# A change to a kernel

A Trainium2 kernel in raw Bass. Each change is traced through the code before it is run; then its result is given, and at the end why.

## The inputs

From the reference program:

~~~python
kernel_name = 'mk_rec_standalone_d1_rec_r8_6bdfae'
_drawn_inputs = setup_inputs
def setup_inputs(seed: int=0):
    np.random.seed(seed)
    _w = jnp.asarray
    def _rec_inputs():
        import jax
        import jax.numpy as jnp
        _rk = jax.random.key(seed)
        r_M = -0.00340659 + 1.00146 * jax.random.normal(jax.random.fold_in(_rk, 1), (512, 512), jnp.float32)
        r_mask = jax.random.bernoulli(jax.random.fold_in(_rk, 2), 0.8999, (1, 512, 6250))
        return (r_M, r_mask)
    r_M, r_mask = _rec_inputs()
    def _L0_rec_setup():
        import jax, jax.numpy as jnp
        import numpy as np
        HEADS = 8
        DIM_HEADS = 64
        LN_EPS = 1e-05
        def layer_norm(x):
            mu = jnp.mean(x, axis=-1, keepdims=True)
            var = jnp.var(x, axis=-1, keepdims=True)
            return (x - mu) / jnp.sqrt(var + LN_EPS)
        key = jax.random.key(seed)
        ks = jax.random.split(key, 12)
        e, n, M_dim, d = (256, 6250, 512, 256)
        inner = HEADS * DIM_HEADS
        s = lambda fan: 1.0 / np.sqrt(fan)
        return {'M': jax.random.normal(ks[0], (e, M_dim), jnp.float32), 'x': jax.random.normal(ks[1], (n, d), jnp.float32), 'mask': jax.random.bernoulli(ks[2], 0.9, (1, e, n)), 'Wq': jax.random.normal(ks[3], (inner, M_dim), jnp.float32) * s(M_dim), 'Wkv': jax.random.normal(ks[4], (2 * inner, d), jnp.float32) * s(d), 'bkv': jax.random.normal(ks[5], (2 * inner,), jnp.float32) * 0.01, 'Wo': jax.random.normal(ks[6], (M_dim, inner), jnp.float32) * s(inner), 'bo': jax.random.normal(ks[7], (M_dim,), jnp.float32) * 0.01, 'W1': jax.random.normal(ks[8], (4 * M_dim, M_dim), jnp.float32) * s(M_dim), 'b1': jax.random.normal(ks[9], (4 * M_dim,), jnp.float32) * 0.01, 'W2': jax.random.normal(ks[10], (M_dim, 4 * M_dim), jnp.float32) * s(4 * M_dim), 'b2': jax.random.normal(ks[11], (M_dim,), jnp.float32) * 0.01}
    _L0_rec_all = _L0_rec_setup()
    _L0_rec_in = {k: v for k, v in _L0_rec_all.items() if k in ('x', 'Wq', 'Wkv', 'bkv', 'Wo', 'bo', 'W1', 'b1', 'W2', 'b2')}
    del _L0_rec_all
    return {'r_M': r_M, 'r_mask': r_mask, 'L0_rec_x': _L0_rec_in['x'], 'L0_rec_Wq': _L0_rec_in['Wq'], 'L0_rec_Wkv': _L0_rec_in['Wkv'], 'L0_rec_bkv': _L0_rec_in['bkv'], 'L0_rec_Wo': _L0_rec_in['Wo'], 'L0_rec_bo': _L0_rec_in['bo'], 'L0_rec_W1': _L0_rec_in['W1'], 'L0_rec_b1': _L0_rec_in['b1'], 'L0_rec_W2': _L0_rec_in['W2'], 'L0_rec_b2': _L0_rec_in['b2']}
def setup_inputs(seed=0):
    import zlib
    import numpy as np
    out = dict(_drawn_inputs(seed))
    spreads = {}
    factors = {'L0_rec_bkv': 5.271, 'L0_rec_bo': 5.614, 'L0_rec_b1': 8.0, 'L0_rec_b2': 6.723}
    for name, (base, spread) in spreads.items():
        noise = np.random.default_rng([zlib.crc32(name.encode()), seed]).standard_normal(out[name].shape)
        drawn = base * np.exp(spread * noise) if base else spread * noise
        out[name] = jnp.asarray(drawn.astype(out[name].dtype))
    for name, factor in factors.items():
        out[name] = (out[name] * factor).astype(out[name].dtype)
    return out
~~~

## The kernel

This version passes the check below. Parts that the changes do not touch are left out, as marked.

~~~python
import math
from contextlib import ExitStack
import concourse.bass as bass
from concourse import mybir
from concourse.alu_op_type import AluOpType as ALU
ACT = mybir.ActivationFunctionType
F32 = mybir.dt.float32
F32R = mybir.dt.float32r
BF16 = mybir.dt.bfloat16
U8 = mybir.dt.uint8
P = 128
E = 512
N = 6250
D = 256
DM = 512
INNER = 512
HEADS = 8
DH = 64
FF = 2048
QT = E // P
PAIRS = HEADS // 2
U = 2 * QT
KT = 7
CHUNK = KT * P
CHUNKS = -(-N // CHUNK)
NPAD = CHUNKS * CHUNK
HALF = CHUNK // 2
TV = 2 * KT
FT = FF // P
DC = D // P
MC = DM // P
BIG = 2.0 ** 100
EPS = 1e-5
SCALE = DH ** -0.5
TERMS = ((0, 0), (0, 1), (1, 0))
RING = 3
TWICE = 3
KEYS_RING = 1
QUAD = 4
LANES = P // QUAD
PAIR_LANDED = 16 * QUAD * QUAD
ROUNDS = (
    ('S E0 E1 W0 W1 W2 W3 X M1 R0 I0',
     'S E0 V1 E1 Z K H L X B1',
     'S E0 E1 F W4 W5 W6 C A X M0 Q',
     'S E0 E1 V2 X B0'),
    ('S E0 E1 W0 W1 W2 W3 X M1',
     'S E0 V3 E1 Z K H L X B1',
     'S E0 E1 F W4 W5 W6 C A X M0',
     'S E0 E1 V4 X B0 I1'),
    ('S E0 V5 E1 W0 W1 X M1',
     'S E0 V6 E1 Z K H J0 L X B1',
     'S E0 E1 F W2 W3 W4 A X R1 M0',
     'S E0 E1 W5 W6 C X B0 J1'),
    ('S E0 E1 W0 W1 W2 W3 X M1',
     'S E0 E1 Z F K H L A X B1',
     'S E0 E1 W4 W5 W6 C X M0',
     'S E0 E1 N0 X B0'),
)
LAST = (
    ('S E0 V5 E1 W0 W1 X M1',
     'S E0 V6 E1 Z K H L X B1',
     'S E0 E1 F W2 W3 W4 A i0 X I2 M0',
     'S E0 E1 W5 v0 W6 d0 X D0 B0'),
    ('S E0 E1 W0 W1 W2 W3 i0 X M1',
     'S E0 E1 Z v0 W4 W5 W6 d0 X D0 B1 O0',
     'S E0 E1 w0 i1 X M0',
     'S E0 E1 w1 v1 X B0'),
)
FIRST = (
    ('S U2 E0 E1 X M1 R0',
     'S E0 E1 Z K H L X B1',
     'S U3 E0 E1 U4 X M0 Q',
     'S U5 E0 E1 U6 X B0'),
    ('S U7 V0 E0 V1 E1 X M1',
     'S E0 E1 Z K H L X B1',
     'S V2 E0 V3 E1 X M0',
     'S E0 V4 E1 X B0'),
)
def chunk_schedule(first, last):
    out = []
    for p in range(PAIRS):
        for t in range(QT):
            table = FIRST if first and p < len(FIRST) else LAST if last and p >= PAIRS - len(LAST) else ROUNDS
            for word in table[p % len(table)][t].split():
                kind, i = word[0], int(word[1:] or 0)
                step = (kind, p, i)
                if kind == "S":
                    step = (kind, p, t)
                elif kind == "E":
                    step = (kind, p, (t, i))
                elif kind == "X":
                    step = (kind, p, t - 1) if t else (kind, p - 1, QT - 1)
                elif kind == "V":
                    step = (kind, 0, i)
                elif kind == "N":
                    if last:
                        continue
                    step = ("V", 1, i)
                elif kind == "U":
                    step = (kind, 0, i)
                elif kind in "WC":
                    step = (kind, p - 2, i)
                elif kind == "w":
                    step = (kind, p - 1, i)
                elif kind in "ivdD":
                    step = (kind, p - 2 + i, (0, 1))
                elif kind in "FA":
                    step = (kind, p - 3, i)
                elif kind in "KHL":
                    step = (kind, p + 1, i)
                elif kind in "MB":
                    step = (kind, p - i, i)
                elif kind == "Z":
                    step = (kind, p - 1, i)
                if first and step[1] < 0 or last and (kind in "JRQ" or step[1] == PAIRS) or not last and kind in "IO":
                    continue
                out.append(step)
    if last:
        a, b = PAIRS - 2, PAIRS - 1
        out.extend([("X", b, 3), ("M", b, 1), ("d", a, (0, 1)), ("B", b, 1), ("D", a, (0, 1)), ("Z", b, 0), ("O", b, 1), ("I", b, 3)])
        out.extend([*(("Y", 0, t) for t in range(QT)), ("i", b, 0), ("v", b, 0), ("w", b, 0), ("d", b, (0,)), ("D", b, (0,))])
        out.extend([*(("Y", 1, t) for t in range(QT)), ("c", 0, 0), ("c", 1, 0), ("c", 2, 0), ("Y", 2, 0), ("Y", 2, 1), ("w", b, 1)])
        out.extend([("l", 0, 0), ("s", 0, 0), ("l", 1, 0), ("d", b, (1,)), ("s", 1, 0), ("D", b, (1,)), ("e", 0, 0), ("m", 0, 0)])
        out.extend([("m", 1, 0), ("Y", 2, 2), ("Y", 2, 3), ("l", 2, 0), ("s", 2, 0), ("e", 1, 0), ("l", 3, 0), ("s", 3, 0), ("e", 2, 0)])
        out.extend([("u", 0, 0), ("u", 1, 0), ("r", 0, 0), ("r", 1, 0), ("m", 2, 0), ("m", 3, 0), ("u", 0, 1), ("u", 1, 1)])
        out.extend([("r", 2, 0), ("r", 3, 0)])
    return out
def build(nc, x, mask, mt, mn, wq, wk, wv, bk, bv, wo, bo, w1, b1, w2, b2, out):
    with ExitStack() as ctx:
        def sb(name, shape, dt, where=ctx):
            return where.enter_context(nc.sbuf_tensor(name, shape, dt))
        def psum(name, shape):
            return ctx.enter_context(nc.psum_tensor(name, shape, F32))
        def sem(name):
            return ctx.enter_context(nc.semaphore(name))
        slot = psum("slot", [P, RING, 2, 512])
        tail = psum("tail", [P, 2, 512])
        tp, outT = tail[:, 0], tail[:, 1]
        ident = sb("ident", [P, P], F32)
        q2 = [sb("q2_hi", [P, PAIRS, E], F32R), sb("q2_lo", [P, PAIRS, E], F32R)]
        acc = sb("acc", [P, PAIRS, QT, P], F32)
        bk_sb = sb("bk_sb", [P, PAIRS], F32)
        bv_sb = sb("bv_sb", [P, PAIRS], F32)
        b1_sb = sb("b1_sb", [P, FT], F32)
        negmax_old = sb("negmax_old", [P, PAIRS, U], F32)
        negmax = sb("negmax", [P, PAIRS, U], F32)
        drop = sb("drop", [P, PAIRS, U], F32)
        alpha = sb("alpha", [P, PAIRS, U], F32)
        psumrow = sb("psumrow", [P, PAIRS, U], F32)
        total = sb("total", [P, PAIRS, U], F32)
        inv = sb("inv", [P, PAIRS, U], F32)
        minus_half = sb("minus_half", [P, 1], F32)
        att = ctx.enter_context(ExitStack())
        wk2 = [sb("wk_hi", [P, DC, INNER], F32R, att), sb("wk_lo", [P, DC, INNER], F32R, att)]
        wv2 = [sb("wv_hi", [P, DC, INNER], F32R, att), sb("wv_lo", [P, DC, INNER], F32R, att)]
        x2 = [sb("x_hi", [P, DC, CHUNK], F32R, att), sb("x_lo", [P, DC, CHUNK], F32R, att)]
        k_raw = sb("k_raw", [P, CHUNK], F32, att)
        kst = [sb("k_hi", [P, 2, CHUNK], F32R, att), sb("k_lo", [P, 2, CHUNK], F32R, att)]
        lower = sb("lower", [P, QT, CHUNK], BF16, att)
        x_raw = sb("x_raw", [P, DC, HALF], F32, att)
        mask_raw = sb("mask_raw", [P, QT, CHUNK], U8, att)
        val = sb("val", [P, KT + TWICE, INNER], F32, att)
        outT_sb = sb("outT_sb", [P, E], F32, att)
        late = att.enter_context(ExitStack())
        x_late = sb("x_late", [P, DC, HALF], F32, late)
        late.close()
        prob = sb("prob", [P, 2, 2, CHUNK], F32, att)
        st = sb("st", [P, 2, QUAD, 2 * KT, 2 * LANES], F32, att)
        moved = att.enter_context(ExitStack())
        pt = sb("pt", [P, 4, QUAD, 2 * KT, 2 * LANES], F32, moved)
        moved.close()
        pre = att.enter_context(ExitStack())
        mt_raw = sb("mt_raw", [P, MC, E], F32, pre)
        wq_raw0 = sb("wq_raw0", [P, MC, P], F32, pre)
        wq_raw = sb("wq_raw", [P, MC, INNER - P], F32, pre)
        wk_raw0 = sb("wk_raw0", [P, DC, P], F32, pre)
        wk_raw = sb("wk_raw", [P, DC, INNER - P], F32, pre)
        wv_raw = sb("wv_raw", [P, DC, INNER], F32, pre)
        wq0 = [sb("wq0_hi", [P, MC, P], F32R, pre), sb("wq0_lo", [P, MC, P], F32R, pre)]
        mt2 = [sb("mt_hi", [P, MC, E], F32R, pre), sb("mt_lo", [P, MC, E], F32R, pre)]
        wq2 = [sb("wq_hi", [P, MC, INNER - P], F32R, pre), sb("wq_lo", [P, MC, INNER - P], F32R, pre)]
        pre.close()
        width = (("wk", DC * INNER * 2 * 4), ("wv", DC * INNER * 2 * 4), ("x2", DC * CHUNK * 2 * 4), ("k_raw", CHUNK * 4),
                 ("kst", 2 * CHUNK * 2 * 4), ("lower", QT * CHUNK * 2), ("x_raw", DC * HALF * 4), ("mask", QT * CHUNK),
                 ("val", (KT + TWICE) * INNER * 4), ("outT", E * 4), ("prob", 4 * CHUNK * 4), ("st0", QUAD * TV * 2 * LANES * 4),
                 ("st1", QUAD * TV * 2 * LANES * 4), ("pt", 0))
        at, start = {}, 0
        for name, size in width:
            at[name], start = start, start + size
        att.close()
        taken = [0]
        def late(name, shape, dt):
            taken[0] += 4 * math.prod(shape[1:])
            return sb(name, shape, dt)
        def up_to(place):
            if at[place] > taken[0]:
                sb(f"kept_{place}", [P, at[place] - taken[0]], U8)
            taken[0] = at[place]
        with ExitStack() as same:
            wo_raw = sb("wo_raw", [P, PAIRS, DM], F32, same)
        wo_lo = late("wo_lo", [P, PAIRS, DM], F32R)
        ao2 = [late("ao_hi", [P, PAIRS, E], F32R), late("ao_lo", [P, PAIRS, E], F32R)]
        wo2 = [late("wo_hi", [P, PAIRS, DM], F32R), wo_lo]
        w1_raw = late("w1_raw", [P, 2, MC, P], F32)
        w2_raw = late("w2_raw", [P, 2, DM], F32)
        b2_sb = late("b2_sb", [P, DM], F32)
        up_to("x_raw")
        m_res = late("m_res", [P, QT, DM], F32)
        invT_sb = late("invT_sb", [P, E], F32)
        bo_sb = late("bo_sb", [P, DM], F32)
        up_to("prob")
        w12 = [late("w1_hi", [P, 2, MC, P], F32R), late("w1_lo", [P, 2, MC, P], F32R)]
        w2_hi = late("w2_hi", [P, 2, DM], F32R)
        stats = late("stats", [P, QT, 6], F32)
        meanvar = late("meanvar", [P, QT, 2], F32)
        var_eps = late("var_eps", [P, QT], F32)
        rstd = late("rstd", [P, QT], F32)
        shift = late("shift", [P, QT], F32)
        up_to("st0")
        hid = late("hid", [P, 2, E], F32)
        hid2 = [late("hid_hi", [P, 2, E], F32R), late("hid_lo", [P, 2, E], F32R)]
        up_to("st1")
        hid2_end = [late("hid_end_hi", [P, E], F32R), late("hid_end_lo", [P, E], F32R)]
        w22_end = [late("w2_end_hi", [P, DM], F32R), late("w2_end_lo", [P, DM], F32R)]
        up_to("pt")
        norm = late("norm", [P, QT, DM], F32)
        mT2 = [late("mT_hi", [P, MC, E], F32R), late("mT_lo", [P, MC, E], F32R)]
        w22 = [w2_hi, late("w2_lo", [P, 2, DM], F32R)]
        wv_in = sem("wv_in")
        mt_in, wq_in, wk_in, x0_in = [[sem(f"{name}_in{i}") for i in range(2)] for name in ("mt", "wq", "wk", "x0")]
        x_in, mask_in, bk_in, bias_in = sem("x_in"), sem("mask_in"), sem("bk_in"), sem("bias_in")
        wo_in, mres_in = sem("wo_in"), sem("mres_in")
        w1_in, w2_in = [sem("w1_in0"), sem("w1_in1")], [sem("w2_in0"), sem("w2_in1")]
        out_done = sem("out_done")
        zeroed, ident_ready = sem("zeroed"), sem("ident_ready")
        mt_hi, wq_hi, wk_hi, wv_hi = sem("mt_hi_s"), sem("wq_hi_s"), sem("wk_hi_s"), sem("wv_hi_s")
        mt_lo, wq_lo, wk_lo, wv_lo = sem("mt_lo_s"), sem("wq_lo_s"), sem("wk_lo_s"), sem("wv_lo_s")
        xhi_ready, xlo_ready = sem("xhi_ready"), sem("xlo_ready")
        filled = [sem(f"filled{j}") for j in range(RING)]
        drained = [sem(f"drained{j}") for j in range(RING)]
        q_filled, q_copied = sem("q_filled"), sem("q_copied")
        qhi_done, qlo_done, khi_done = sem("qhi_done"), sem("qlo_done"), sem("khi_done")
        k0_hi, klo_done = sem("k0_hi"), sem("klo_done")
        lower_ready = sem("lower_ready")
        exp_done = sem("exp_done")
        xposed = sem("xposed")
        landed = [sem(f"landed{b}") for b in range(4)]
        v_filled, v_copied = sem("v_filled"), sem("v_copied")
        f_filled, acc_added = sem("f_filled"), sem("acc_added")
        pv_done = sem("pv_done")
        outT_copied = sem("outT_copied")
        acc_scaled = sem("acc_scaled")
        drop_ready, alpha_ready = sem("drop_ready"), sem("alpha_ready")
        total_scaled, stats_kept = sem("total_scaled"), sem("stats_kept")
        inv_ready, stayed = sem("inv_ready"), sem("stayed")
        aohi, aolo = sem("aohi_s"), sem("aolo_s")
        wohi, wolo, mres_ready = sem("wohi_s"), sem("wolo_s"), sem("mres_ready")
        proj_done, m_ready, ln_step, mres2 = sem("proj_done"), sem("m_ready"), sem("ln_step"), sem("mres2")
        mT_filled, mThi, mTlo = sem("mT_filled"), sem("mThi_s"), sem("mTlo_s")
        w1hi, w1lo, w2hi, w2lo = sem("w1hi_s"), sem("w1lo_s"), sem("w2hi_s"), sem("w2lo_s")
        hid_filled, hidhi, hid_f32, hidlo = sem("hid_filled"), sem("hidhi_s"), sem("hid_f32"), sem("hidlo_s")
        shift_ready, var_kept = sem("shift_ready"), sem("var_kept")
        var_ready, rstd_ready = sem("var_ready"), sem("rstd_ready")
        invT_filled, invT_copied, half_done, half_scaled = sem("invT_filled"), sem("invT_copied"), sem("half_done"), sem("half_scaled")
        down_done, z_ready = sem("down_done"), sem("z_ready")
        def in_register(eng, value):
            return value if isinstance(value, int) else eng.to_reg(value)
        def rows(half):
            return slice(DH * half, DH * half + DH)
        def x_taken(c):
            return 2 * c + 2
        def val_at(kt, parity):
            return kt if kt < TWICE and parity else TWICE + kt
        first_q = slot[:, 1, 0]
        def q_bank(p):
            return tp if p == 2 else outT
        def v_in_outT(c, p, i):
            return isinstance(c, int) and c == 0 and p == 0 and i in (1, 3)
        def pair_no(c, p):
            return c * PAIRS + p
        def is_past(n, bound):
            return not isinstance(n, int) or n >= bound
        def unit_use(c, p, t, h):
            at = 2 * t + h + (1 if t >= 2 else 0)
            before = 3 * pair_no(c, p) + at // RING + (1 if at % RING == 0 else 0)
            if isinstance(c, int) and c == CHUNKS - 1 and p == PAIRS - 1 and t >= 2 and at % RING == KEYS_RING:
                before -= 1
            return at % RING, before
        def keys_use(n):
            return 3 * (n - 1) + 1
        def move_buf(p, g):
            return 2 * (p % 2) + g
        def moved_in_place(c, p):
            return c == CHUNKS - 1 and p == PAIRS - 1
        def turns(c, p):
            return ((1, 2), (3,)) if moved_in_place(c, p) else ((0, 1, 2), (3,))
        def landed_by(c, p):
            return PAIR_LANDED * moves(c, p) - (16 * QUAD if moved_in_place(c, p) else 0)
        def moves(c, p):
            return 2 * c + p // 2 + 1
        def chunks(eng, body):
            for c in range(CHUNKS):
                body(c, chunk_schedule(c == 0, c == CHUNKS - 1), c % 2)
        def hidden_tiles(eng, body):
            for j in range(2):
                body(0, j)
            with eng.Fori(2, FT - 3, 2) as i:
                for j in range(2):
                    body(i, j)
            for j in range(2):
                body(FT - 2, j)
        def is_last(n):
            return isinstance(n, int) and n == FT - 1
        def hid_split(n, j, part):
            return hid2_end[part][:] if is_last(n) else hid2[part][:, j]
        def w2_split(n, j, part):
            return w22_end[part][:] if is_last(n) else w22[part][:, j]
        def per_head(stat, p):
            v = stat[:, p, :].rearrange("p (h t) -> p t h", h=2)
            return v.unsqueeze(3).to_broadcast([P, QT, 2, DH])
        def head(p, h):
            start = P * (p % PAIRS) + DH * h
            return slice(start, start + DH)
        def m_bank(t):
            bank = (outT, slot[:, 2, 1], tp, outT)[t]
            return bank.rearrange("p (k n) -> p k n", k=MC)
        def out_bank(p):
            return tp if p == PAIRS - 1 else outT
        def row_bank(p):
            return slot[:, 2, 0] if p == PAIRS - 1 else tp
        def halves_of(parts):
            return slice(parts[0] * E // 2, (parts[-1] + 1) * E // 2)
        def by_quadrant(t, order):
            return t.rearrange(f"p ({order}) -> p a t i", a=QUAD, t=2, i=LANES)
        def splits(p, parts):
            return p + parts[0] + 1
        def scaled(p, parts):
            return 2 * p + parts[-1] + 1
        def by_head(t):
            return t.rearrange("p t (h d) -> p t h d", h=2)
        def key_half(p, b, part):
            return kst[part][:, p % 2, b * HALF:b * HALF + HALF]
        block = ctx.enter_context(nc.Block())
        @block.sync
        def _(sp):
# ... lines 347 to 358 left out
            sp.dma_start(wv_raw[:], wv).then_inc(wv_in, 16)
            sp.dma_start(bv_sb[:], bv).then_inc(bias_in, 16)
            sp.dma_start(b1_sb[:], b1).then_inc(bias_in, 16)
            def body(c, sched, parity):
                for kind, p, i in sched:
                    if kind == "M":
                        n, buf = pair_no(c, p), move_buf(p, i)
                        read = in_register(sp, KT * (n - 1)) if is_past(n, 2) else None
                        written = in_register(sp, 2 * (QT * n + 2 * i + 2))
                        sp.wait_ge(wv_lo, 1)
                        if isinstance(n, int) and n == 0:
                            sp.wait_ge(wk_lo, 2)
                        if isinstance(n, int) and n < 2:
                            sp.wait_ge(q_filled, PAIRS if n else 1)
                        if read is not None:
                            sp.wait_ge(pv_done, read)
                        sp.wait_ge(xposed, written)
                        for turn in turns(c, p)[0]:
                            for a in (0, 2, 1, 3):
                                b = (a + turn) % QUAD
                                sp.dma_start(pt[LANES * b:LANES * b + LANES, buf, a],
                                             st[LANES * a:LANES * a + LANES, i, b]).then_inc(landed[buf], 16)
                    if kind == "R":
                        taken = in_register(sp, x_taken(c) + i)
                        sp.wait_ge(zeroed, 2)
                        sp.wait_ge(xhi_ready, taken)
                        sp.wait_ge(xlo_ready, taken)
                        src = x[c + 1] if isinstance(c, int) else x[bass.ds(c + 1, 1)].rearrange("a p k n -> (a p) k n")
                        sp.dma_start(x_raw[:], src[:, :, i * HALF:i * HALF + HALF]).then_inc(x_in, 16)
                    if kind == "Q":
                        lowered = in_register(sp, (c + 1) * QT)
                        sp.wait_ge(zeroed, 2)
                        sp.wait_ge(lower_ready, lowered)
                        src = mask[c + 1] if isinstance(c, int) else mask[bass.ds(c + 1, 1)].rearrange("a p k n -> (a p) k n")
                        sp.dma_start(mask_raw[:], src).then_inc(mask_in, 16)
                    if kind == "I" and i == 0:
                        sp.wait_ge(xlo_ready, 2 * CHUNKS)
                        sp.wait_ge(lower_ready, CHUNKS * QT)
                        sp.dma_start(m_res[:, :QT - 1], mn[:, :QT - 1]).then_inc(mres_in, 16)
                    if kind == "I" and i == 1:
                        sp.wait_ge(pv_done, KT * PAIRS * (CHUNKS - 1))
                        sp.dma_start(m_res[:, QT - 1:], mn[:, QT - 1:]).then_inc(mres_in, 16)
                        sp.dma_start(bo_sb[:], bo.to_broadcast([P, DM])).then_inc(mres_in, 16)
                    if kind == "I" and i == 2:
                        sp.wait_ge(filled[KEYS_RING], keys_use(pair_no(c, PAIRS - 1)) + 1)
                        sp.dma_start(wo_raw[:], wo).then_inc(wo_in, 16)
                    if kind == "I" and i == 3:
                        sp.wait_ge(klo_done, PAIRS * CHUNKS - 1)
                        for j, used in unit_use(c, p, QT - 1, 0), unit_use(c, p, QT - 1, 1):
                            sp.wait_ge(filled[j], used + 1)
                        for j in range(2):
                            sp.dma_start(w1_raw[:, j], w1[j]).then_inc(w1_in[j], 16)
                            sp.dma_start(w2_raw[:, j], w2[j]).then_inc(w2_in[j], 16)
                        sp.dma_start(b2_sb[:], b2.to_broadcast([P, DM])).then_inc(bias_in, 16)
            chunks(sp, body)
            with sp.Fori(2, FT - 1, 2) as i:
                for j in range(2):
                    for taken in (w1hi, w1lo, w2hi, w2lo):
                        sp.wait_ge(taken, i - 1 + j)
                    sp.dma_start(w1_raw[:, j], w1[bass.ds(i + j, 1)].rearrange("a p k n -> (a p) k n")).then_inc(w1_in[j], 16)
                    sp.dma_start(w2_raw[:, j], w2[bass.ds(i + j, 1)].rearrange("a p n -> (a p) n")).then_inc(w2_in[j], 16)
            for t in range(QT):
                sp.wait_ge(z_ready, t + 1)
                sp.dma_start(out[t], norm[:, t]).then_inc(out_done, 16)
            sp.wait_ge(out_done, 16 * QT)
        @block.gpsimd
        def _(pool):
            nc.gpsimd.memset(ident[:], 0.0).then_inc(zeroed, 1)
            nc.gpsimd.memset(total[:], 0.0)
            nc.gpsimd.memset(minus_half[:], -0.5)
            nc.gpsimd.memset(acc[:], 0.0)
            nc.gpsimd.memset(negmax_old[:], 3e38).then_inc(zeroed, 1)
            pool.wait_ge(zeroed, 2)
            nc.gpsimd.affine_select(out=ident[:], in_=ident[:], compare_op=ALU.not_equal, fill=1.0, base=0,
                                    pattern=[[-1, P]], channel_multiplier=1).then_inc(ident_ready, 1)
            def lower_tile(t):
                nc.gpsimd.tensor_scalar(lower[:, t], mask_raw[:, t], -1.0, -BIG, ALU.add, ALU.mult).then_inc(lower_ready, 1)
            pool.wait_ge(mask_in, 16)
            for t in range(2):
                lower_tile(t)
            pool.wait_ge(wk_hi, 2)
            nc.gpsimd.tensor_tensor(wk2[1][:, :, P:], wk_raw[:], wk2[0][:, :, P:], ALU.subtract).then_inc(wk_lo, 1)
            for t in range(2, QT):
                lower_tile(t)
            def body(c, sched, parity):
                final = isinstance(c, int) and c == CHUNKS - 1
                if final:
                    pool.wait_ge(lower_ready, CHUNKS * QT)
                    nc.gpsimd.memset(lower[:, :, N - c * CHUNK:], 2 * BIG).then_inc(lower_ready, 1)
                for kind, p, i in sched:
                    if kind == "Z":
                        n, own = pair_no(c, p), p % PAIRS
                        pool.wait_ge(exp_done, U * (n + 1))
                        nc.gpsimd.tensor_tensor(drop[:, own], negmax[:, own], negmax_old[:, own], ALU.subtract).then_inc(drop_ready, 1)
                        read = in_register(pool, n + 1)
                        pool.wait_ge(zeroed, 2)
                        pool.wait_ge(drop_ready, read)
                        nc.gpsimd.tensor_copy(negmax_old[:, own], negmax[:, own]).then_inc(stats_kept, 1)
                        pool.wait_ge(alpha_ready, n + 1)
                        nc.gpsimd.tensor_tensor(total[:, own], total[:, own], alpha[:, own], ALU.mult).then_inc(total_scaled, 1)
                        pool.wait_ge(total_scaled, n + 1)
                        nc.gpsimd.tensor_tensor(total[:, own], total[:, own], psumrow[:, own], ALU.add).then_inc(stats_kept, 1)
                        if is_past(n, PAIRS):
                            pool.wait_ge(acc_added, n - PAIRS + 1)
                        nc.gpsimd.tensor_tensor(by_head(acc[:, own]), by_head(acc[:, own]), per_head(alpha, own), ALU.mult).then_inc(acc_scaled, 1)
                    if kind == "U" and i % 2 == 1:
                        own = i // 2
                        pool.wait_ge(q_copied, own)
                        nc.gpsimd.tensor_copy(q2[0][:, own], outT_sb[:]).then_inc(qhi_done, 1)
                        pool.wait_ge(qhi_done, own + 1)
                        nc.gpsimd.tensor_tensor(q2[1][:, own], outT_sb[:], q2[0][:, own], ALU.subtract).then_inc(qlo_done, 1)
                        if own == 1:
                            pool.wait_ge(wv_hi, 1)
                            nc.gpsimd.tensor_tensor(wv2[1][:], wv_raw[:], wv2[0][:], ALU.subtract).then_inc(wv_lo, 1)
                    if kind == "L":
                        copied, done = in_register(pool, keys_use(pair_no(c, p)) + 1), in_register(pool, pair_no(c, p))
                        pool.wait_ge(zeroed, 2)
                        pool.wait_ge(drained[KEYS_RING], copied)
                        nc.gpsimd.tensor_copy(kst[0][:, p % 2], k_raw[:]).then_inc(khi_done, 1)
                        pool.wait_ge(zeroed, 2)
                        pool.wait_ge(khi_done, done)
                        nc.gpsimd.tensor_tensor(kst[1][:, p % 2], k_raw[:], kst[0][:, p % 2], ALU.subtract).then_inc(klo_done, 1)
                    if kind == "J":
                        half = slice(i * HALF, i * HALF + HALF)
                        read, made = in_register(pool, keys_use(pair_no(c, PAIRS - 1)) + 1), in_register(pool, KT * (c + 1))
                        loaded, taken = in_register(pool, 16 * (2 * c + i + 1)), in_register(pool, x_taken(c) + i + 1)
                        pool.wait_ge(zeroed, 2)
                        if i == 0:
                            pool.wait_ge(v_filled, made)
                            pool.wait_ge(filled[KEYS_RING], read)
                        pool.wait_ge(x_in, loaded)
                        nc.gpsimd.tensor_copy(x2[0][:, :, half], x_raw[:]).then_inc(xhi_ready, 1)
                        pool.wait_ge(xhi_ready, taken)
                        nc.gpsimd.tensor_tensor(x2[1][:, :, half], x_raw[:], x2[0][:, :, half], ALU.subtract).then_inc(xlo_ready, 1)
                    if kind == "S" and p == PAIRS - 1 and not final:
                        j, before = unit_use(c, p, i, 1)
                        read, loaded = in_register(pool, before + 1), in_register(pool, 16 * (c + 2))
                        pool.wait_ge(zeroed, 2)
                        if i == 0:
                            pool.wait_ge(mask_in, loaded)
                        pool.wait_ge(drained[j], read)
                        lower_tile(i)
                    if kind == "O" and i == 0:
                        pool.wait_ge(wo_in, 16)
                        pool.wait_ge(v_filled, KT * CHUNKS)
                        nc.gpsimd.tensor_copy(wo2[0][:], wo_raw[:]).then_inc(wohi, 1)
                        pool.wait_ge(wohi, 1)
                        nc.gpsimd.tensor_tensor(wo2[1][:], wo_raw[:], wo2[0][:], ALU.subtract).then_inc(wolo, 1)
                    if kind == "O" and i == 1:
                        pool.wait_ge(mres_in, 16 * 3)
                        nc.gpsimd.tensor_tensor(m_res[:], m_res[:], bo_sb[:].unsqueeze(1).to_broadcast([P, QT, DM]), ALU.add).then_inc(mres_ready, 1)
                    if kind == "M" and moved_in_place(c, p):
                        n = pair_no(c, p)
                        pool.wait_ge(pv_done, KT * (n - 1))
                        pool.wait_ge(xposed, 2 * (QT * n + 2 * i + 2))
                        for a in range(QUAD):
                            own = slice(LANES * a, LANES * a + LANES)
                            nc.gpsimd.tensor_copy(pt[own, move_buf(p, i), a], st[own, i, a]).then_inc(stayed, 1)
                            pool.wait_ge(stayed, QUAD * i + a + 1)
                    if kind == "l":
                        inv_deviation(p, 0)
                    if kind == "r":
                        pool.wait_ge(bias_in, 16 * 3)
                        pool.wait_ge(m_ready, p + 1)
                        nc.gpsimd.tensor_tensor(m_res[:, p], norm[:, p], b2_sb[:], ALU.add).then_inc(mres2, 1)
            def inv_deviation(t, before):
                pool.wait_ge(var_ready, before + t + 1)
                nc.gpsimd.tensor_scalar(var_eps[:, t:t + 1], meanvar[:, t, 1:2], EPS, None, ALU.add).then_inc(var_kept, 1)
                pool.wait_ge(var_kept, before + t + 1)
                nc.gpsimd.tensor_tensor(rstd[:, t:t + 1], var_eps[:, t:t + 1], minus_half[:], ALU.pow).then_inc(rstd_ready, 1)
                pool.wait_ge(rstd_ready, before + t + 1)
                nc.gpsimd.tensor_scalar(shift[:, t:t + 1], meanvar[:, t, 0:1], rstd[:, t:t + 1], -1.0, ALU.mult, ALU.mult).then_inc(shift_ready, 1)
            chunks(pool, body)
            def hidden_lo(i, j):
                pool.wait_ge(hidhi, i + j + 1)
                nc.gpsimd.tensor_tensor(hid_split(i + j, j, 1), hid[:, j], hid_split(i + j, j, 0), ALU.subtract).then_inc(hidlo, 1)
            hidden_tiles(pool, hidden_lo)
            for t in range(QT):
                inv_deviation(t, QT)
        @block.scalar
        def _(act):
            def keys_hi(p, j):
                nc.scalar.activation(kst[0][:, p % 2].rearrange("p (b n) -> p b n", b=2), slot[:, j, :, :HALF],
                                     ACT.Identity, bias=bk_sb[:, p:p + 1]).then_inc(k0_hi, 1)
            act.wait_ge(wk_in[0], 16)
            nc.scalar.copy(wk2[0][:, :, :P], wk_raw0[:]).then_inc(wk_hi, 1)
            for b in range(2):
                cols = slice(b * HALF, b * HALF + HALF)
                act.wait_ge(x0_in[b], 16)
                nc.scalar.copy(x2[0][:, :, cols], (x_raw, x_late)[b][:]).then_inc(xhi_ready, 1)
            act.wait_ge(wq_in[0], 16)
            nc.scalar.copy(wq0[0][:], wq_raw0[:]).then_inc(wq_hi, 1)
            for i in range(2):
                part = slice(i * MC // 2, (i + 1) * MC // 2)
                act.wait_ge(mt_in[i], 16)
                nc.scalar.copy(mt2[0][:, part], mt_raw[:, part]).then_inc(mt_hi, 1)
            act.wait_ge(bk_in, 16)
            act.wait_ge(filled[0], 1)
            keys_hi(0, 0)
            act.wait_ge(wq_in[1], 16)
            nc.scalar.copy(wq2[0][:], wq_raw[:]).then_inc(wq_hi, 1)
            act.wait_ge(q_filled, 1)
            nc.scalar.activation(q2[0][:, 0], first_q, ACT.Identity, scale=-SCALE).then_inc(qhi_done, 1)
            act.wait_ge(wk_in[1], 16)
            nc.scalar.copy(wk2[0][:, :, P:], wk_raw[:]).then_inc(wk_hi, 1)
            def body(c, sched, parity):
                for kind, p, i in sched:
                    n = pair_no(c, p)
                    if kind == "E":
                        t, h = i
                        j, before = unit_use(c, p, t, h)
                        act.wait_ge(drained[j], before + 1)
                        unit, u = prob[:, t % 2, h], QT * h + t
                        nc.scalar.activation(unit, unit, ACT.Exp, bias=negmax[:, p, u:u + 1], scale=-1.0,
                                             accum_out=psumrow[:, p, u:u + 1]).then_inc(exp_done, 1)
                    if kind == "V":
                        own = c + p
                        act.wait_ge(v_filled, KT * own + i + 1)
                        if i < TWICE and is_past(own, 2):
                            act.wait_ge(pv_done, KT * (PAIRS * (own - 1) - 1) + i + 1)
                        if i >= TWICE and is_past(own, 1):
                            act.wait_ge(pv_done, KT * (PAIRS * own - 1) + i + 1)
                        nc.scalar.copy(val[:, val_at(i, parity ^ p)], outT if v_in_outT(c, p, i) else tp).then_inc(v_copied, 1)
                    if kind == "U" and i % 2 == 1:
                        own = i // 2
                        act.wait_ge(q_filled, own + 1)
                        if own >= 2:
                            act.wait_ge(qlo_done, own)
                        nc.scalar.activation(outT_sb[:], q_bank(own), ACT.Identity, scale=-SCALE).then_inc(q_copied, 1)
                        if own == 1:
                            act.wait_ge(wv_in, 16)
                            nc.scalar.copy(wv2[0][:], wv_raw[:]).then_inc(wv_hi, 1)
                    if kind == "H":
                        act.wait_ge(filled[KEYS_RING], keys_use(n) + 1)
                        if is_past(n, 2):
                            act.wait_ge(klo_done, n - 1)
                        nc.scalar.activation(k_raw[:].rearrange("p (b n) -> p b n", b=2), slot[:, KEYS_RING, :, :HALF],
                                             ACT.Identity, bias=bk_sb[:, p % PAIRS:p % PAIRS + 1]).then_inc(drained[KEYS_RING], 1)
                    if kind == "C":
                        act.wait_ge(pv_done, KT * (n + 1))
                        if isinstance(n, int) and n == 0:
                            act.wait_ge(qlo_done, PAIRS)
                        if is_past(n, 1):
                            act.wait_ge(f_filled, n)
                        nc.scalar.copy(outT_sb[:].rearrange("p (g t a i) -> p g a t i", g=2, a=QUAD, t=2),
                                       outT.rearrange("p (g a t i) -> p g a t i", g=2, a=QUAD, t=2)).then_inc(outT_copied, 1)
                    if kind == "B":
                        buf = move_buf(p, i)
                        read = in_register(act, KT * (n - 1)) if is_past(n, 2) else None
                        written = in_register(act, 2 * (QT * n + 2 * i + 2))
                        act.wait_ge(zeroed, 2)
                        if isinstance(n, int) and n == 0:
                            act.wait_ge(wv_lo, 1)
                            act.wait_ge(wk_lo, 2)
                        if isinstance(n, int) and n < 2:
                            act.wait_ge(q_filled, PAIRS if n else 1)
                        if read is not None:
                            act.wait_ge(pv_done, read)
                        act.wait_ge(xposed, written)
                        for turn in turns(c, p)[1]:
                            for a in (0, 2, 1, 3):
                                b = (a + turn) % QUAD
                                act.dma_start(pt[LANES * b:LANES * b + LANES, buf, a],
                                              st[LANES * a:LANES * a + LANES, i, b]).then_inc(landed[buf], 16)
                    if kind == "Z":
                        act.wait_ge(drop_ready, n + 1)
                        nc.scalar.activation(alpha[:, p % PAIRS], drop[:, p % PAIRS], ACT.Exp).then_inc(alpha_ready, 1)
                    if kind == "v":
                        act.wait_ge(invT_filled, p + 1)
                        if p > 0:
                            act.wait_ge(half_scaled, 2 * p)
                        nc.scalar.copy(invT_sb[:], row_bank(p)).then_inc(invT_copied, 1)
                    if kind == "d":
                        act.wait_ge(half_scaled, scaled(p, i))
                        nc.scalar.activation(ao2[0][:, p, halves_of(i)], outT_sb[:, halves_of(i)], ACT.Identity,
                                             bias=bv_sb[:, p:p + 1]).then_inc(aohi, 1)
                    if kind == "c" and p < 2:
                        up_weights_hi(p, p)
                    if kind == "c" and p == 2:
                        down_weights_hi(0, 0)
                    if kind == "s":
                        layer_scale(p, 0, m_ready)
                    if kind == "m":
                        act.wait_ge(mT_filled, p + 1)
                        nc.scalar.copy(mT2[0][:, :, P * p:P * p + P], m_bank(p)).then_inc(mThi, 1)
            def up_weights_hi(n, j):
                act.wait_ge(w1_in[j], (n - j) * 8 + 16)
                nc.scalar.copy(w12[0][:, j], w1_raw[:, j]).then_inc(w1hi, 1)
            def down_weights_hi(n, j):
                act.wait_ge(w2_in[j], (n - j) * 8 + 16)
                nc.scalar.copy(w2_split(n, j, 0), w2_raw[:, j]).then_inc(w2hi, 1)
            def layer_scale(t, before, done):
                act.wait_ge(shift_ready, before + t + 1)
                nc.scalar.activation(norm[:, t], norm[:, t], ACT.Identity, scale=rstd[:, t:t + 1], bias=shift[:, t:t + 1]).then_inc(done, 1)
            chunks(act, body)
            def hidden_f32(i, j):
                n = i + j
                act.wait_ge(hid_filled, n + 1)
                if not isinstance(n, int) or n >= 2:
                    act.wait_ge(hidlo, n - 1)
                nc.scalar.activation(hid[:, j], slot[:, 2, j], ACT.Relu, bias=b1_sb[:, bass.ds(n, 1)]).then_inc(hid_f32, 1)
                if not isinstance(n, int) or n + 2 < FT:
                    up_weights_hi(n + 2, j)
                if not isinstance(n, int) or n + 1 < FT:
                    if not isinstance(n, int) or 0 < n < FT - 2:
                        act.wait_ge(down_done, n)
                    down_weights_hi(n + 1, 1 - j)
# ... lines 666 to 669 left out
        def _(dve):
            def keys_lo(p, j):
                nc.vector.scalar_tensor_tensor(
                    out=kst[1][:, p % 2].rearrange("p (b n) -> p b n", b=2), in0=slot[:, j, :, :HALF], scalar=bk_sb[:, p:p + 1],
                    in1=kst[0][:, p % 2].rearrange("p (b n) -> p b n", b=2), op0=ALU.add, op1=ALU.subtract).then_inc(drained[j], 1)
# ... lines 675 to 695 left out
            def body(c, sched, parity):
                final = isinstance(c, int) and c == CHUNKS - 1
                for kind, p, i in sched:
                    n = pair_no(c, p)
                    if kind == "S":
                        masks = taken = None
                        if p == 0 and (i == 0 or not final):
                            masks = in_register(dve, CHUNKS * QT + 1 if final else c * QT + i + 1)
                        if i == 0 and is_past(n, PAIRS):
                            taken = in_register(dve, 2 * (n - PAIRS + 1))
# ... lines 706 to 758 left out
                    if kind == "l":
                        if p == 0:
                            dve.wait_ge(mres_ready, 1)
                            dve.wait_ge(xposed, 2 * QT * PAIRS * CHUNKS)
                        dve.wait_ge(proj_done, p + 1)
                        layer_norm(p, slot[:, p // 2, p % 2], 0)
# ... lines 765 to 772 left out
            def layer_norm(t, src, before):
                nc.vector.tensor_tensor(norm[:, t], src, m_res[:, t], ALU.add).then_inc(ln_step, 1)
                dve.wait_ge(ln_step, 2 * (before + t) + 1)
                nc.vector.bn_stats(stats[:, t], norm[:, t]).then_inc(ln_step, 1)
                dve.wait_ge(ln_step, 2 * (before + t) + 2)
                nc.vector.bn_aggr(meanvar[:, t], stats[:, t]).then_inc(var_ready, 1)
            def up_weights_lo(n, j):
                dve.wait_ge(w1hi, n + 1)
                nc.vector.tensor_tensor(w12[1][:, j], w1_raw[:, j], w12[0][:, j], ALU.subtract).then_inc(w1lo, 1)
            def down_weights_lo(n, j):
                dve.wait_ge(w2hi, n + 1)
                nc.vector.tensor_tensor(w2_split(n, j, 1), w2_raw[:, j], w2_split(n, j, 0), ALU.subtract).then_inc(w2lo, 1)
            chunks(dve, body)
            def hidden_hi(i, j):
                n = i + j
                dve.wait_ge(hid_f32, n + 1)
                nc.vector.tensor_copy(hid_split(n, j, 0), hid[:, j]).then_inc(hidhi, 1)
                if not isinstance(n, int) or n + 2 < FT:
                    up_weights_lo(n + 2, j)
                if not isinstance(n, int) or n + 1 < FT:
                    down_weights_lo(n + 1, 1 - j)
# ... lines 794 to 799 left out
        def _(pe):
            def products(dst, stationary, moving, terms):
                for n, (a, b, k) in enumerate(terms):
                    last = nc.tensor.matmul(dst, stationary(a, k), moving(b, k), start=(n == 0), stop=(n == len(terms) - 1))
                return last
            def split(width):
                return [(a, b, k) for a, b in TERMS for k in range(width)]
            def keys_half(p, j, b):
                return products(slot[:, j, b, :HALF], lambda a, k: wk2[a][:, k, P * p:P * p + P],
                                lambda m, k: x2[m][:, k, b * HALF:b * HALF + HALF], split(DC))
# ... lines 810 to 826 left out
            def project(t, start, end):
                terms = [(a, b, k) for k in range(start, end) for a, b in TERMS]
                for n, (a, b, k) in enumerate(terms):
                    last = nc.tensor.matmul(slot[:, t // 2, t % 2], ao2[a][:, k, P * t:P * t + P], wo2[b][:, k],
                                            start=(start == 0 and n == 0), stop=(end == PAIRS and n == len(terms) - 1))
                return last
            def bank_plan(c, sched):
                plan, last = {}, None
                for step in sched:
                    if step[0] in "VF" and not v_in_outT(c, step[1], step[2]):
                        plan[step], last = last, step
                return plan
            def tp_free(c, before):
                if before is None and isinstance(c, int) and c == 0:
                    pe.wait_ge(q_copied, 2)
                    return
                if before is None:
                    pe.wait_ge(v_copied, KT * c + 1)
                elif before[0] == "V":
                    pe.wait_ge(v_copied, KT * (c + before[1]) + before[2] + 1)
                else:
                    pe.wait_ge(acc_added, pair_no(c, before[1]) + 1)
            def ring_free(c):
                emptied = dict(unit_use(c, PAIRS - 1, t, h) for t in range(QT) for h in range(2))
                for j in range(RING):
                    pe.wait_ge(drained[j], emptied[j] + 1)
            def accumulator(p, n, tiles):
                pe.wait_ge(acc_scaled, n + 1)
                for t in tiles:
                    columns = by_quadrant(out_bank(p)[:, halves_of((t // 2,))], "a t i")
                    nc.tensor.matmul(columns[:, :, t % 2], acc[:, p, t], ident[:].rearrange("p (a i) -> p a i", a=QUAD),
                                     start=(t == tiles[0]), stop=False)
            by_moving = sorted(split(MC), key=lambda term: term[1])
            def body(c, sched, parity):
                final = c == CHUNKS - 1
                banks = bank_plan(c, sched)
                for step in sched:
                    kind, p, i = step
                    n = pair_no(c, p)
                    if kind == "S":
                        if isinstance(c, int) and c == 0 and i == 0:
                            pe.wait_ge(qlo_done, p + 1)
                        if i == 0 and is_past(n, 1):
                            pe.wait_ge(klo_done, n)
                        uses = [unit_use(c, p, i, h) for h in range(2)]
                        for j, before in uses:
# ... lines 873 to 1006 left out
            def up(n, j):
                pe.wait_ge(w1lo, n + 1)
                pe.wait_ge(hid_f32, n - 1)
                for i, (a, b, k) in enumerate(by_moving):
                    last = nc.tensor.matmul(slot[:, 2, j], w12[a][:, j, k], mT2[b][:, k], start=(i == 0), stop=(i == len(by_moving) - 1))
                last.then_inc(hid_filled, 1)
            def down(n, j, t, first, last_one):
                for i, (a, b) in enumerate(TERMS):
                    last = nc.tensor.matmul(slot[:, t // 2, t % 2], hid_split(n, j, a)[:, P * t:P * t + P], w2_split(n, j, b),
                                            start=first and i == 0, stop=last_one and i == len(TERMS) - 1)
                return last
            def down_tiles(n, j, first=False):
                pe.wait_ge(w2lo, n + 1)
                pe.wait_ge(hidlo, n + 1)
                for t in range(QT):
                    last = down(n, j, t, first, False)
                last.then_inc(down_done, 1)
# ... lines 1024 to 1045 left out
def layouts(a):
# ... lines 1047 to 1054 left out
    def rows(w, k):
        return w.T.reshape(k, P, -1).transpose(1, 0, 2)
    return {
        "x": x.reshape(CHUNKS, CHUNK, DC, P).transpose(0, 3, 2, 1),
        "mask": mask.reshape(QT, P, CHUNKS, CHUNK).transpose(2, 1, 0, 3),
        "mt": rows(m, MC),
        "mn": m.reshape(QT, P, DM).transpose(1, 0, 2),
# ... lines 1062 to 1073 left out
def kernel(**inputs):
    import numpy as np
    import concourse.bacc as bacc
    from concourse.bass_utils import run_bass_kernel_spmd
    arrays = {f"in_{k}": np.ascontiguousarray(v) for k, v in layouts({k: np.asarray(v) for k, v in inputs.items()}).items()}
    nc = bacc.Bacc("TRN2", target_bir_lowering=False, num_devices=1)
    aps = {k[3:]: nc.dram_tensor(k, v.shape, mybir.dt.from_np(v.dtype), kind="ExternalInput").ap() for k, v in arrays.items()}
    out = nc.dram_tensor("out_z", (QT, P, DM), F32, kind="ExternalOutput").ap()
    build(nc, **aps, out=out)
    r = run_bass_kernel_spmd(nc, [arrays], core_ids=[0])
    return r.results[0]["out_z"].reshape(E, DM)
~~~

## The check

Each version is built for the chip and then run in the instruction-level simulator with its race detector on. The run must end, and the outputs must be finite and agree with the reference within bounds. A version can fail by a data race, a semaphore race, a deadlock, NaN or inf, wrong values, a read of memory that it has not written, or a refusal by the build. The simulator fills memory that was never written with NaN and refuses most reads of bytes that still belong to an earlier tile.

## Change 1, to the kernel above

~~~diff
--- before.py
+++ after.py
@@ -62,9 +62,9 @@
      'S E0 V6 E1 Z K H L X B1',
      'S E0 E1 F W2 W3 W4 A i0 X I2 M0',
      'S E0 E1 W5 v0 W6 d0 X D0 B0'),
-    ('S E0 E1 W0 W1 W2 W3 i0 X M1',
-     'S E0 E1 Z v0 W4 W5 W6 d0 X D0 B1 O0',
-     'S E0 E1 w0 i1 X M0',
+    ('S E0 E1 W0 W1 W2 W3 i0 X M1 O0',
+     'S E0 E1 Z v0 W4 W5 W6 d0 X D0 B1',
+     'S E0 E1 w0 i1 X O1 M0',
      'S E0 E1 w1 v1 X B0'),
 )
 FIRST = (
@@ -118,11 +118,11 @@
                 out.append(step)
     if last:
         a, b = PAIRS - 2, PAIRS - 1
-        out.extend([("X", b, 3), ("M", b, 1), ("d", a, (0, 1)), ("B", b, 1), ("D", a, (0, 1)), ("Z", b, 0), ("O", b, 1), ("I", b, 3)])
+        out.extend([("Z", b, 0), ("X", b, 3), ("M", b, 1), ("d", a, (0, 1)), ("B", b, 1), ("D", a, (0, 1)), ("I", b, 3)])
         out.extend([*(("Y", 0, t) for t in range(QT)), ("i", b, 0), ("v", b, 0), ("w", b, 0), ("d", b, (0,)), ("D", b, (0,))])
-        out.extend([*(("Y", 1, t) for t in range(QT)), ("c", 0, 0), ("c", 1, 0), ("c", 2, 0), ("Y", 2, 0), ("Y", 2, 1), ("w", b, 1)])
-        out.extend([("l", 0, 0), ("s", 0, 0), ("l", 1, 0), ("d", b, (1,)), ("s", 1, 0), ("D", b, (1,)), ("e", 0, 0), ("m", 0, 0)])
-        out.extend([("m", 1, 0), ("Y", 2, 2), ("Y", 2, 3), ("l", 2, 0), ("s", 2, 0), ("e", 1, 0), ("l", 3, 0), ("s", 3, 0), ("e", 2, 0)])
+        out.extend([*(("Y", 1, t) for t in range(QT)), ("Y", 2, 0), ("Y", 2, 1), ("c", 0, 0), ("c", 1, 0), ("w", b, 1)])
+        out.extend([("l", 0, 0), ("s", 0, 0), ("c", 2, 0), ("l", 1, 0), ("s", 1, 0), ("e", 0, 0), ("e", 1, 0), ("d", b, (1,)), ("D", b, (1,))])
+        out.extend([("m", 0, 0), ("m", 1, 0), ("Y", 2, 2), ("Y", 2, 3), ("l", 2, 0), ("s", 2, 0), ("l", 3, 0), ("s", 3, 0), ("e", 2, 0)])
         out.extend([("u", 0, 0), ("u", 1, 0), ("r", 0, 0), ("r", 1, 0), ("m", 2, 0), ("m", 3, 0), ("u", 0, 1), ("u", 1, 1)])
         out.extend([("r", 2, 0), ("r", 3, 0)])
     return out
@@ -501,6 +501,7 @@
                     if kind == "O" and i == 0:
                         pool.wait_ge(wo_in, 16)
                         pool.wait_ge(v_filled, KT * CHUNKS)
+                        pool.wait_ge(klo_done, PAIRS * CHUNKS - 1)
                         nc.gpsimd.tensor_copy(wo2[0][:], wo_raw[:]).then_inc(wohi, 1)
                         pool.wait_ge(wohi, 1)
                         nc.gpsimd.tensor_tensor(wo2[1][:], wo_raw[:], wo2[0][:], ALU.subtract).then_inc(wolo, 1)
~~~

### Trace

1. The diff, hunk by hunk.
 - `LAST[1]`: `O0` moves from the end of t=1 to the end of t=0. `O1` enters at t=2, after `X` and before `M0`. Touches `wo_raw`, `wo_hi`, `wo_lo`, `m_res`, `bo_sb`; semaphores `wo_in`, `v_filled`, `wohi`, `wolo`, `mres_in`, `mres_ready`.
 - Tail: `("Z", b, 0)` moves to the front and `O` leaves. `c` 0 and 1 now follow `Y` 2,0 and 2,1; `c` 2 follows `s` 0. `s` 1, `e` 0 and `e` 1 precede `d`/`D` of (b,(1,)), and `e` 1 precedes `m` 0 and `Y` 2,2.
 - Pool `O0`: one more wait, `klo_done` at `PAIRS * CHUNKS - 1`.

2. Constants. CHUNK = 896 and CHUNKS = 7, so pairs run 0 to 27. In the last chunk p=2 takes `LAST[0]` and p=3 takes `LAST[1]`. KT * CHUNKS = 49 and the new bound is 27.

3. Can `klo_done` reach 27 before `O0`? The printed increment is in pool `L`, one per pair n >= 1, with `done = pair_no(c, p)` and a `khi_done` wait of the same count. That gives 27 over pairs 1 to 27. Pair 27's `L` sits in `LAST[0]` t=1 (p+1 = 3), ahead of `O0` in pool's own stream. The sync step `I` 3 waits for the same 27. The wait can be met.

4. What does the `wo_hi` write cover? Offsets: wk 0, wv 8192, x2 16384 to 30720, k_raw 30720 to 34304, kst from 34304. `wo_lo` takes 0 to 8192, `ao2` up to 24576, `wo_hi` 24576 to 32768. So `wo_hi` lies over `x_lo` and the first 2048 bytes of `k_raw`.
 - The last `k_raw` reads are the two pool instructions in `L`; the second increments `klo_done`, so the new wait closes them. The `H` writer is ordered through `drained[KEYS_RING]`.
 - `x_lo` is read by value matmuls (`v_filled` 49) and key matmuls. `I` 2 waits `filled[KEYS_RING]` at pair 27's use before loading `wo_raw`, and `O0` waits `wo_in`. Both readers are closed.

5. Can `O0` at t=0 deadlock? `wo_in` comes from `I` 2 in `LAST[0]` t=2, which needs only pair 27's keys, made in t=1. `v_filled` 49 needs `V6`, also `LAST[0]` t=1. Neither needs a later pool instruction. Pool's `Z` of pair 26, now behind `O0`, is only delayed. `wo_lo` still overwrites `wo_raw` in place after `wohi`.

6. Is `m_res` ready for `O1` at t=2? `wait_ge(mres_in, 16 * 3)` needs `I` 0 (one DMA) and `I` 1 (two). `I` 1 waits `pv_done` 7*4*6 = 168, which the `W6` of pair 23 in `ROUNDS[1]` t=2 meets. `I` 1 is in t=3 of that round, well before. All three transfers need 48, so no partial count passes.
 - Bytes: `m_res` 55808 to 64000, `invT_sb` to 66048, `bo_sb` to 68096. These cover `x_raw`, `mask_raw` and `val` slots 0 to 2. Chunk 6 has parity 0, so `val_at` gives slot 3 and up. The values in use are not touched, and `O1` writes only `m_res`, whose DMAs have landed. The printed reader, `layer_norm`, comes after `mres_ready` 1. Closed.

7. Does `Z` of pair 27 at the front of the tail form a cycle? Pool waits `exp_done` 8*28 = 224; every `E` precedes `Z` on ScalarE. Pool then produces `drop_ready` 28, ScalarE answers with `alpha_ready`, and pool waits `acc_added` 27-4+1 = 24, which is pair 23's `A`, in `LAST[0]` t=2. ScalarE, held at `Z`, owes pool nothing else first.
 - Pool's preceding step is `M` of (3,0): `pv_done` 182 (pairs up to 25, whose `W6` is in t=1) and `xposed` 2*(108+2) = 220, from t=2's `X`. Both come before the tail.
 - `negmax` is stable: the `E` reads follow `drained`, and no `S` is left to rewrite it. `psumrow` is complete at `exp_done` 224. Any `Z` handling on VectorE or TensorE lies in left-out lines.

8. After `Z`, pool reaches `M` of (3,1): `pv_done` 182 again and `xposed` 224 from `X` (b,3). `X` on the left-out VectorE side comes directly after `Z`; pool's `Z` does not wait on it. ScalarE's `B` follows `d` of a, with its own `xposed` wait. No order is reversed between a producer and its consumer.

9. The `c` steps. `c` 0 and 1 write `w1_hi` in the old `prob` bytes. They still follow ScalarE's `d` (b,(0,)), whose wait `half_scaled` is 2*3+0+1 = 7, so the rearrangement only delays them. `c` 2 is later too. The wait `w1_in[j]` is 16 for n = j; `w2_in[0]` is 16 for n = 0. `w2_lo` sits at pt+24576 to pt+28672, inside move buffers 0 and 1; pair 27 uses buffers 2 and 3 from pt+28672. No new overlap.

10. Could `c` 2 between `s` 0 and `l` 1 block? ScalarE's `s` 0 needs pool `l` 0, which needs VectorE's `bn_aggr` of `l` 0. ScalarE then does `c` 2, and a VectorE lower half would wait for `w2hi` 1 after its own `l` 0. Then `l` 1 runs on VectorE and pool, then `s` 1. The chain goes one way.

11. `s` 1 before `d` (b,(1,)). `s` 1 waits `shift_ready` 2, hence `proj_done` 2, hence `Y` (2,1), which precedes `w` (b,1) in TensorE's order and needs the first half of `ao`. `d` (b,(1,)) waits `half_scaled` 8, which rests on the `w` (b,1) work, ahead of `l` 0 in schedule. Nothing in `s` 1 needs the second half.

12. `e` 1 before `m` 0 and `Y` (2,2). The body of `e` is left out. By `m_bank`, tile 1 goes to `slot[:, 2, 1]`, tile 0 to `outT`. In the old order ScalarE ran `m` 1, waiting `mT_filled` 2, before `s` 2.
 - Is `slot[:, 2, 1]` free? The last pair's ring-2 units are at = 2, 5 and 8. The row bank `slot[:, 2, 0]`, written at `v` (b,0), shares that slot's drain and is earlier; its bank is a different one, and the Trainium skill's PSUM page states that different banks do not collide. `project` uses only slots 0 and 1. The wait itself is unseen.
 - Cycle: `s` 1 by step 11 needs no later TensorE work. `d`, `D` then feed `Y` (2,2) and (2,3).

13. `m` 0 and `m` 1 stay ahead of `s` 2, and `e` 2 still follows `s` 3, so the reuse of `outT` for tile 3 comes after `m` 0 in the streams as before. `mT_hi` lies at pt+8192 to pt+16384, again in buffers 0 and 1, finished with pair 26. Counts of `w1hi`, `w2hi`, `m_ready` and `aohi` keep their order on ScalarE: `d` (b,(0,)) before `d` (b,(1,)), `s` 0 to 3.

14. Weighing. No fault follows from the printed lines. The riskiest access is the earlier `wo_hi` write over `k_raw`, closed by `pool.wait_ge(klo_done, PAIRS * CHUNKS - 1)`. The remaining doubt is any unseen `e` or `Z` body on TensorE or VectorE. The forecast is a pass.

Verdict before the run: it passes the check (chance of passing: 82 in 100).

### Result

The version passed the check.

## Why change 1 passed

A near version failed with a data race:

~~~text
RaceCondition: Single-core race (core 0)
WRITE(wo_hi) without proper synchronization with prior op READ(k_raw) which is Pool instruction #256, but this WRITE is only synchronized with Pool instructions through #255.
Prior Instruction I-1648 :  PL TensorTensor wait:S[khi_done]>=27 out=[dt.float32r@k_lo_set+896:[[1792, 128], [1, 896]]] in=[dt.float32@k_raw_set:[[896, 128], [1, 896]], dt.float32r@k_hi_set+896:[[1792, 128], [1, 896]]] op=AluOpType.subtract  update:S[klo_done]++1
Current Instruction I-1651 :  PL TensorCopy wait:S[v_filled]>=49 out=[dt.float32r@wo_hi_set:[[2048, 128], [1, 2048]]] in=[dt.float32@wo_raw_set:[[2048, 128], [1, 2048]]]  update:S[wohi_s]++1
~~~

From that version to this one:

~~~diff
--- before.py
+++ after.py
@@ -502,4 +502,5 @@
                         pool.wait_ge(wo_in, 16)
                         pool.wait_ge(v_filled, KT * CHUNKS)
+                        pool.wait_ge(klo_done, PAIRS * CHUNKS - 1)
                         nc.gpsimd.tensor_copy(wo2[0][:], wo_raw[:]).then_inc(wohi, 1)
                         pool.wait_ge(wohi, 1)
~~~

It holds because `O0` moved up to a place directly behind the last `L` in Pool's stream, and the change added a wait there. `wo_hi` occupies bytes 24576 to 32768 and `k_raw` starts at 30720, so the copy into `wo2[0]` overwrites the first 2048 bytes of `k_raw`. The last reader is the subtract in `L` for pair 27, which increments `klo_done` for the 27th time.

The line `pool.wait_ge(klo_done, PAIRS * CHUNKS - 1)` waits for exactly that.

The near version lacks only this line. Its message names the pair: I-1648, the subtract with `S[klo_done]++1`, is Pool instruction #256; I-1651, the write of `wo_hi`, is synchronized only through #255. The waits on `wo_in` and `v_filled` do not cover the subtract: `I` 2 waits for the key matmuls, not for Pool's split of them.

In the kernel before the change, `Z` of pair 26 stood between `L` and `O0`. Its waits on Pool's own later increments, such as `drop_ready`, likely carried the order (not named by any message). The rule the checker applies, from the message and the repair: program order on Pool does not order a write after an earlier read; a completion wait does.

On a chip. No chip run of this version is shown, and a pass in the simulator leaves that open.

The trace in hindsight. The forecast was right. Step 4 decided it: it found the 2048 shared bytes and closed them with the new `klo_done` wait, the pair that the near version's message names. Step 3's bound also recounts: 27 increments, one for each of pairs 1 to 27.

The offsets, `exp_done` 224, `pv_done` 168 and 182, `xposed` 220 and 224, and `half_scaled` 7 and 8 all recount.

Steps 7, 10 and 12 rested partly on left-out lines of VectorE and TensorE. The pass settles those doubts for the checker. Step 5 noted that `Z` of pair 26 was now behind `O0`, but the trace did not ask whether the waits in that `Z` had ordered `O0` after `L` before the change.

To carry over. When a Pool write moves up past other Pool steps, find which waits in those steps ordered it after earlier Pool reads of the same bytes, and check that a wait that covers the last reader's completion, or an explicit drain, replaces them.
